# A change to a kernel

A Trainium2 kernel in Tile. Each change is traced through the code before it is run; then its result is given, and at the end why.

## The inputs

The reference program's inputs, by name, type and shape:

~~~text
x: float32 [625, 1024]
src: int32 [10000]
dst: int32 [10000]
L0_gnn_W: float32 [1024, 1024]
L0_gnn_b: float32 [1024]
L0_ffn_lin0_w: float32 [1024, 1024]
L0_ffn_lin0_b: float32 [1024]
L0_ffn_swi1_w1: float32 [1024, 1024]
L0_ffn_swi1_b1: float32 [1024]
L0_ffn_swi1_w2: float32 [1024, 1024]
L0_ffn_swi1_b2: float32 [1024]
L0_ffn_gate_w: float32 [8, 1024]
L0_ffn_exp_w1: float32 [8, 1024, 1024]
L0_ffn_exp_w3: float32 [8, 1024, 1024]
L0_ffn_exp_w2: float32 [8, 1024, 1024]
L0_ffn_sh_w1: float32 [1024, 2048]
L0_ffn_sh_w3: float32 [1024, 2048]
L0_ffn_sh_w2: float32 [2048, 1024]
L0_ffn_lin1_w: float32 [1024, 1024]
L0_ffn_lin1_b: float32 [1024]
L0_ffn_swi2_w1: float32 [1024, 1024]
L0_ffn_swi2_b1: float32 [1024]
L0_ffn_swi2_w2: float32 [1024, 1024]
L0_ffn_swi2_b2: float32 [1024]
~~~

## The kernel

This version passes the check below.

~~~python
from contextlib import ExitStack
import concourse.bass as bass
import concourse.tile as tile
from concourse import mybir
from concourse.masks import make_identity
from concourse._compat import with_exitstack
F32 = mybir.dt.float32
F32R = mybir.dt.float32r
F16 = mybir.dt.float16
I32 = mybir.dt.int32
AF = mybir.ActivationFunctionType
ALU = mybir.AluOpType
AX = mybir.AxisListType
PSUM = bass.MemoryType.PSUM
DRAM = bass.MemoryType.DRAM
N = 625
T = 125
NT = N // T
E = 10000
EC = E // T
EG = 32
NH = 313
D = 1024
KT = D // 128
C = 512
NC = D // C
CW = 256
NP = 626
HALVES = ((0, 312), (312, NP))
NE = 8
TOPK = 4
CAP = 352
SLOTS = ((0, 128), (128, 256), (256, CAP))
NS = NE * CAP
EPS = 1e-5
@with_exitstack
def gnn_moe_kernel(ctx: ExitStack, tc: tile.TileContext, x, src, dst, gnn_wT, gnn_b, col_b, gate_wT,
                   lin0_w, swi1_w1, swi1_w2, exp_w1, exp_w3, exp_w2, sh_w1, sh_w3, sh_w2,
                   lin1_w, swi2_w1, swi2_w2, out):
    nc = tc.nc
    const = ctx.enter_context(tc.tile_pool(name="const", bufs=1))
    slab = ctx.enter_context(tc.tile_pool(name="slab", bufs=1))
    raws = ctx.enter_context(tc.tile_pool(name="raws", bufs=2))
    halves = ctx.enter_context(tc.tile_pool(name="halves", bufs=2))
    work = ctx.enter_context(tc.tile_pool(name="work", bufs=2))
    small = ctx.enter_context(tc.tile_pool(name="small", bufs=2))
    dram = ctx.enter_context(tc.tile_pool(name="dram", bufs=1, space=DRAM))
    ps = ctx.enter_context(tc.tile_pool(name="ps", bufs=8, space=PSUM))
    def bank(shape):
        return ps.tile(shape, F32, tag="ps", name="ps")
    def tok(t):
        return slice(t * T, (t + 1) * T)
    def f32(ap):
        return ap.bitcast(F32)
    def split(hi, lo, v):
        nc.scalar.copy(hi, v)
        nc.vector.tensor_sub(lo, v, f32(hi))
    def product(p, pairs):
        n = len(pairs)
        for i, ((ah, al), (bh, bl)) in enumerate(pairs):
            nc.tensor.matmul(p, ah, bl, start=i == 0, stop=False)
            nc.tensor.matmul(p, ah, bh, start=False, stop=False)
            nc.tensor.matmul(p, al, bh, start=False, stop=i == n - 1)
    def cols(w, c):
        return w[:, c * CW:(c + 1) * CW].rearrange("(k p) n -> p k n", p=128)
    def rows(w, c, h):
        return w[h * 512:(h + 1) * 512, c * C:(c + 1) * C].rearrange("(k p) n -> p k n", p=128)
    def by_rows(w):
        return [rows(w, c, h) for c in range(NC) for h in range(2)]
    def by_cols(*ws):
        return [cols(w, c) for c in range(D // CW) for w in ws]
    shared = [(sh_w1[:, s * D:(s + 1) * D], sh_w3[:, s * D:(s + 1) * D], sh_w2[s * D:(s + 1) * D, :])
              for s in range(2)]
    experts = [(exp_w1[e], exp_w3[e], exp_w2[e]) for e in range(NE)]
    order = by_rows(gnn_wT) + by_cols(lin0_w) + by_cols(swi1_w1, swi1_w2)
    for w1, w3, w2 in [shared[0]] + experts + [shared[1]]:
        order += by_cols(w1, w3) + by_rows(w2)
    order += by_cols(lin1_w) + by_cols(swi2_w1, swi2_w2)
    loaded, parts, at = [], [], [0]
    def load(upto):
        while len(loaded) < min(upto, len(order)):
            w = order[len(loaded)]
            t = raws.tile([128, w.shape[1], w.shape[2]], F32, tag="raw", name="raw")
            nc.sync.dma_start(t, w)
            loaded.append(t)
    def convert(upto):
        while len(parts) < min(upto, len(order)):
            load(len(parts) + 1)
            r = loaded[len(parts)]
            hi = halves.tile(list(r.shape), F32R, tag="wh", name="wh")
            lo = halves.tile(list(r.shape), F32R, tag="wl", name="wl")
            split(hi, lo, r)
            parts.append((hi, lo))
    def weight():
        i = at[0]
        at[0] += 1
        convert(i + 1)
        load(i + 3)
        return parts[i]
    def ahead():
        convert(at[0] + 1)
        load(at[0] + 2)
    def rsqrt(v, name):
        shape = list(v.shape)
        s = small.tile(shape, F32, tag="rs_s", name="rs_s")
        nc.scalar.activation(s, v, AF.Sqrt)
        r = small.tile(shape, F32, tag="rs_r", name="rs_r")
        nc.vector.reciprocal(r, s)
        q = small.tile(shape, F32, tag="rs_q", name="rs_q")
        nc.vector.tensor_mul(q, r, r)
        nc.vector.tensor_mul(q, q, v)
        nc.vector.tensor_scalar(q, q, -0.5, 1.5, op0=ALU.mult, op1=ALU.add)
        o = const.tile(shape, F32, name=name)
        nc.vector.tensor_mul(o, r, q)
        return o
    def ln_stats(xt, mv):
        st = small.tile([T, 2, 6], F32, tag="bn", name="bn")
        for h in range(2):
            nc.vector.bn_stats(st[:, h, :], xt[:, h * 512:(h + 1) * 512])
        nc.vector.bn_aggr(mv, st.rearrange("p a b -> p (a b)"))
    def pair(shape, tag, name):
        t = slab.tile([shape[0], 2] + shape[1:], F32R, tag=tag, name=name)
        return t
    def transposed(src_t, dst, t):
        for g in range(2):
            p = bank([128, 4, T])
            for j in range(4):
                i = 4 * g + j
                nc.tensor.transpose(p[:, j, :], src_t[:, i * 128:(i + 1) * 128], ident[:T, :T])
            split(dst[:, 0, 4 * g:4 * g + 4, tok(t)], dst[:, 1, 4 * g:4 * g + 4, tok(t)], p)
    ei = const.tile([T, 2, EC], I32)
    nc.sync.dma_start(ei[:, 0, :], src.rearrange("(p c) -> p c", p=T))
    nc.sync.dma_start(ei[:, 1, :], dst.rearrange("(p c) -> p c", p=T))
    xr = slab.tile([T, NT, D], F32, tag="D", name="xr")
    for t in range(NT):
        nc.scalar.dma_start(xr[:, t, :], x[tok(t), :])
    gb = work.tile([T, D], F32, tag="gb", name="gb", bufs=1)
    nc.scalar.dma_start(gb, bass.AP(tensor=gnn_b.tensor, offset=gnn_b.offset, ap=[[0, T], [1, D]]))
    cb = const.tile([128, 6, KT], F32)
    nc.scalar.dma_start(cb, col_b)
    gw = const.tile([128, KT, NE], F32)
    nc.scalar.dma_start(gw, gate_wT)
    node = const.tile([T, N], F16)
    nc.gpsimd.iota(node, pattern=[[1, N]], base=0, channel_multiplier=0, allow_small_or_imprecise_dtypes=True)
    ef = const.tile([T, 2, EC], F32)
    nc.vector.tensor_copy(ef, ei)
    upper = const.tile([T, EC], F32)
    nc.vector.tensor_scalar(upper, ef[:, 0, :], float(NH), None, op0=ALU.is_ge)
    rmod = const.tile([T, EC], F32)
    nc.vector.scalar_tensor_tensor(rmod, upper, -float(NH), ef[:, 0, :], op0=ALU.mult, op1=ALU.add)
    digit = const.tile([T, EC], F32)
    nc.vector.tensor_scalar(digit, upper, 4095.0, 1.0, op0=ALU.mult, op1=ALU.add)
    ident = const.tile([128, 128], F32)
    make_identity(nc, ident)
    ones = const.tile([T, 1], F32)
    nc.vector.memset(ones, 1.0)
    prep = slab.tile([T, NT, 2, N + 1], F32, tag="S2", name="prep")
    raw = prep[:, :, 0, :]
    pint = prep[:, :, 1, :].bitcast(I32)
    xnT = pair([128, KT, NP], "S1", "xnT")
    mv1 = const.tile([T, NT, 2], F32)
    def layernorm_in():
        for t in range(NT):
            ln_stats(xr[:, t, :], mv1[:, t, :])
        var = const.tile([T, NT], F32, name="var1")
        nc.vector.tensor_scalar(var, mv1[:, :, 1], EPS, None, op0=ALU.add)
        return rsqrt(var, "rstd1")
    groups = [range(c, min(c + EG, EC)) for c in range(0, EC, EG)]
    for gi, g in enumerate(groups):
        pa = [bank([T, NH]) for _ in range(NT)]
        for c in g:
            oh_r = work.tile([T, NH], F16, tag="oh_r", name="oh_r", bufs=3)
            nc.vector.tensor_scalar(oh_r, node[:, :NH], rmod[:, c:c + 1], digit[:, c:c + 1],
                                    op0=ALU.is_equal, op1=ALU.mult)
            oh_c = work.tile([T, N], F16, tag="oh_c", name="oh_c", bufs=3)
            nc.vector.tensor_scalar(oh_c, node, ef[:, 1, c:c + 1], None, op0=ALU.is_equal)
            for k in range(NT):
                nc.tensor.matmul(pa[k], oh_c[:, tok(k)], oh_r, start=c == g[0], stop=c == g[-1])
            if gi == 0 and c == 12:
                rstd1 = layernorm_in()
            if gi > 0 and c - g[0] in (3, 6, 9, 12, 15)[:NT]:
                if gi == 1:
                    t = (c - g[0]) // 3 - 1
                    xn = work.tile([T, D], F32, tag="xn", name="xn", bufs=1)
                    nc.vector.tensor_scalar(xn, xr[:, t, :], mv1[:, t, 0:1], rstd1[:, t:t + 1],
                                            op0=ALU.subtract, op1=ALU.mult)
                    transposed(xn, xnT, t)
        for k in range(NT):
            nc.scalar.copy(pint[:, k, :NH], pa[k])
            nc.vector.tensor_scalar(pint[:, k, NH:], pint[:, k, :NH], 12, None, op0=ALU.logical_shift_right)
            nc.vector.tensor_scalar(pint[:, k, :NH], pint[:, k, :NH], 4095, None, op0=ALU.bitwise_and)
            if gi == 0:
                nc.vector.tensor_copy(raw[:, k, :], pint[:, k, :])
            else:
                nc.vector.tensor_add(raw[:, k, :], raw[:, k, :], pint[:, k, :])
            if gi == len(groups) - 1:
                nc.vector.tensor_add(raw[:, k, tok(k)], raw[:, k, tok(k)], ident[:T, :T])
        if gi == 0:
            ahead()
    AT = pair([T, NT, NP], "S3", "AT")
    split(AT[:, 0], AT[:, 1], raw)
    hs = pair([T, NT, D], "S2", "hs")
    for c in range(NC):
        pt = [bank([T, C]) for _ in range(NT)]
        for h in range(2):
            wh, wl = weight()
            for t in range(NT):
                for k in range(4):
                    kk = 4 * h + k
                    f, l = h == 0 and k == 0, h == 1 and k == 3
                    ah, al = xnT[:, 0, kk, tok(t)], xnT[:, 1, kk, tok(t)]
                    nc.tensor.matmul(pt[t], ah, wl[:, k, :], start=f, stop=False)
                    nc.tensor.matmul(pt[t], ah, wh[:, k, :], start=False, stop=False)
                    nc.tensor.matmul(pt[t], al, wh[:, k, :], start=False, stop=l)
            ahead()
            if c == 0 and h == 0:
                pd = bank([T, NT])
                for t in range(NT):
                    for k in range(NT):
                        nc.tensor.matmul(pd[:, t:t + 1], raw[:, k, tok(t)], ones, start=k == 0, stop=k == NT - 1)
                deg = const.tile([T, NT], F32)
                nc.vector.tensor_copy(deg, pd)
                dis = rsqrt(deg, "dis")
        for t in range(NT):
            v = work.tile([T, C], F32, tag="v", name="v")
            cs = slice(c * C, (c + 1) * C)
            nc.vector.tensor_add(v, pt[t], gb[:, cs])
            nc.vector.tensor_scalar(v, v, dis[:, t:t + 1], None, op0=ALU.mult)
            split(hs[:, 0, t, cs], hs[:, 1, t, cs], v)
    x1_d = dram.tile([N, D], F32, name="x1_d")
    XT = pair([128, KT, NP], "S1", "XT")
    nc.vector.memset(f32(XT[:, :, :, N:]), 0.0)
    xn2 = {}
    def aggregate(t):
        for c in range(NC):
            p = bank([T, C])
            cs = slice(c * C, (c + 1) * C)
            product(p, [((AT[:, 0, k, tok(t)], AT[:, 1, k, tok(t)]), (hs[:, 0, k, cs], hs[:, 1, k, cs]))
                        for k in range(NT)])
            nc.vector.scalar_tensor_tensor(xr[:, t, cs], p, dis[:, t:t + 1], xr[:, t, cs], op0=ALU.mult, op1=ALU.add)
        nc.scalar.dma_start(x1_d[tok(t), :], xr[:, t, :])
        mv = const.tile([T, 2], F32, name=f"mv2_{t}")
        ln_stats(xr[:, t, :], mv)
        var = small.tile([T, 1], F32, tag="var2", name="var2")
        nc.vector.tensor_scalar(var, mv[:, 1:2], EPS, None, op0=ALU.add)
        r = rsqrt(var, f"rstd2_{t}")
        xn = work.tile([T, D], F32, tag="xn", name="xn", bufs=1)
        nc.vector.tensor_scalar(xn, xr[:, t, :], mv[:, 0:1], r, op0=ALU.subtract, op1=ALU.mult)
        xn2[t] = xn
    for t in range(NT):
        aggregate(t)
        if t > 0:
            transposed(xn2[t - 1], XT, t - 1)
    def pairs_of(w, j, r, a, b):
        wh, wl = w
        js = slice(j * 128, (j + 1) * 128)
        return [((wh[:, k, js], wl[:, k, js]), (r[:, 0, k, a:b], r[:, 1, k, a:b])) for k in range(KT)]
    def linear(bias, r, o, between=None):
        for c in range(D // CW):
            w = weight()
            for hn, (a, b) in enumerate(HALVES):
                for j in range(2):
                    i = 2 * c + j
                    p = bank([128, b - a])
                    product(p, pairs_of(w, j, r, a, b))
                    bi = cb[:, bias, i:i + 1]
                    nc.scalar.activation(o[:, 0, i, a:b], p, AF.Identity, bias=bi)
                    nc.vector.scalar_tensor_tensor(o[:, 1, i, a:b], p, bi, f32(o[:, 0, i, a:b]),
                                                   op0=ALU.add, op1=ALU.subtract)
                if c == 0 and hn == 0 and between:
                    between()
            ahead()
    def gated(r, spans, put, bias=None, between=None):
        for c in range(D // CW):
            w1 = weight()
            gs = {}
            for j in range(2):
                for a, b in spans:
                    gs[j, a] = bank([128, b - a])
                    product(gs[j, a], pairs_of(w1, j, r, a, b))
            ahead()
            w2 = weight()
            for j in range(2):
                i = 2 * c + j
                for a, b in spans:
                    u = bank([128, b - a])
                    product(u, pairs_of(w2, j, r, a, b))
                    g = gs[j, a]
                    s = work.tile([128, max(CAP, NP - HALVES[1][0])], F32, tag="sig", name="sig")[:, :b - a]
                    if bias is None:
                        nc.scalar.activation(s, g, AF.Sigmoid)
                        nc.vector.tensor_mul(s, g, s)
                    else:
                        b1 = cb[:, bias, i:i + 1]
                        nc.scalar.activation(s, g, AF.Sigmoid, bias=b1)
                        nc.vector.scalar_tensor_tensor(s, g, b1, s, op0=ALU.add, op1=ALU.mult)
                    put(i, a, b, s, u)
            ahead()
            if between and c in between:
                between[c]()
    H0 = pair([128, KT, NP], "S2", "H0")
    linear(0, XT, H0, between=lambda: transposed(xn2[NT - 1], XT, NT - 1))
    H1 = slab.tile([128, KT, NP], F32, tag="S3", name="H1")
    H1T = pair([128, KT, NP], "S1", "H1T")
    def put_h1(i, a, b, s, u):
        nc.vector.scalar_tensor_tensor(H1[:, i, a:b], u, cb[:, 2, i:i + 1], s, op0=ALU.add, op1=ALU.mult)
        split(H1T[:, 0, i, a:b], H1T[:, 1, i, a:b], H1[:, i, a:b])
    gated(H0, HALVES, put_h1, bias=1)
    H1T_d = dram.tile([128, 2, KT, NP], F32, name="H1T_d")
    nc.scalar.dma_start(H1T_d, f32(H1T))
    def tile8(name, dt=F32):
        return const.tile([T, NT, NE], dt, name=name)
    def tile1(name):
        return const.tile([T, NT], F32, name=name)
    def over_e(v):
        return v[:, :, None].to_broadcast([T, NT, NE])
    full = [T, NT, NE, NE]
    je = const.tile([T, NE, NE], F32)
    nc.gpsimd.iota(je, pattern=[[-1, NE], [1, NE]], base=0, channel_multiplier=0,
                   allow_small_or_imprecise_dtypes=True)
    earlier = const.tile([T, NE, NE], F32)
    nc.vector.tensor_scalar(earlier, je, 0.0, None, op0=ALU.is_lt)
    kk = const.tile([T, TOPK], F32)
    nc.gpsimd.iota(kk, pattern=[[1, TOPK]], base=0, channel_multiplier=0, allow_small_or_imprecise_dtypes=True)
    eslot = const.tile([T, NE], F32)
    nc.gpsimd.iota(eslot, pattern=[[CAP, NE]], base=0, channel_multiplier=0, allow_small_or_imprecise_dtypes=True)
    spare = const.tile([T, NT, TOPK], F32)
    nc.gpsimd.iota(spare, pattern=[[T * TOPK, NT], [1, TOPK]], base=NS, channel_multiplier=TOPK,
                   allow_small_or_imprecise_dtypes=True)
    pq = const.tile([T, T], F32)
    nc.gpsimd.iota(pq, pattern=[[1, T]], base=0, channel_multiplier=-1, allow_small_or_imprecise_dtypes=True)
    before = const.tile([T, T], F16)
    nc.vector.tensor_scalar(before, pq, 0.0, None, op0=ALU.is_gt)
    ones_h = const.tile([T, T], F16)
    nc.vector.memset(ones_h, 1.0)
    Xs = dram.tile([NS + N * TOPK, D], F32, name="Xs")
    Ys = dram.tile([NS, D], F32, name="Ys")
    zero = work.tile([128, D], F32, tag="xn", name="zero", bufs=1)
    nc.gpsimd.memset(zero, 0.0)
    fills = []
    for r in range(0, NS, 128):
        fills.append(nc.scalar.dma_start(Xs[r:r + 128, :], zero))
    R = {}
    def logits():
        pl = bank([T, NT, NE])
        for t in range(NT):
            for k in range(KT):
                nc.tensor.matmul(pl[:, t, :], H1[:, k, tok(t)], gw[:, k, :], start=k == 0, stop=k == KT - 1)
        lg = tile8("lg")
        nc.vector.tensor_copy(lg, pl)
        red = tile1("red")
        nc.vector.tensor_reduce(red, lg, AX.X, ALU.max)
        nc.vector.tensor_sub(lg, lg, over_e(red))
        sc = tile8("sc")
        nc.scalar.activation(sc, lg, AF.Exp)
        tot = tile1("tot")
        nc.vector.tensor_reduce(tot, sc, AX.X, ALU.add)
        rec = tile1("rec")
        nc.vector.reciprocal(rec, tot)
        nc.vector.tensor_mul(sc, sc, over_e(rec))
        sc_j = sc[:, :, None, :].to_broadcast(full)
        sc_e = sc[:, :, :, None].to_broadcast(full)
        gt = small.tile(full, F32, tag="gt", name="gt", bufs=1)
        tie = small.tile(full, F32, tag="tie", name="tie", bufs=1)
        ea = earlier[:, None, :, :].to_broadcast(full)
        nc.vector.tensor_tensor(tie, sc_j, sc_e, ALU.is_equal)
        nc.vector.tensor_mul(tie, tie, ea)
        nc.vector.tensor_tensor(gt, sc_j, sc_e, ALU.is_gt)
        nc.vector.tensor_add(gt, gt, tie)
        rank = tile8("rank")
        nc.vector.tensor_reduce(rank, gt, AX.X, ALU.add)
        m = tile8("m")
        nc.vector.tensor_scalar(m, rank, TOPK - 0.5, None, op0=ALU.is_lt)
        nc.vector.tensor_mul(sc, sc, m)
        tot4 = tile1("tot4")
        nc.vector.tensor_reduce(tot4, sc, AX.X, ALU.add)
        rec4 = tile1("rec4")
        nc.vector.reciprocal(rec4, tot4)
        nc.vector.tensor_mul(sc, sc, over_e(rec4))
        nc.vector.tensor_mul(tie, m[:, :, None, :].to_broadcast(full), ea)
        kidx = tile8("kidx")
        nc.vector.tensor_reduce(kidx, tie, AX.X, ALU.add)
        mh = tile8("mh", F16)
        nc.vector.tensor_copy(mh, m)
        mc = tile8("mc", F16)
        nc.vector.memset(mc[:, 0, :], 0.0)
        for t in range(1, NT):
            nc.vector.tensor_add(mc[:, t, :], mc[:, t - 1, :], mh[:, t - 1, :])
        R.update(sc=sc, m=m, kidx=kidx, mh=mh, mc=mc)
    H1n = slab.tile([T, NT, D], F32, tag="D", name="H1n")
    def token_rows():
        for t in range(NT):
            for g in range(2):
                p = bank([T, C])
                for j in range(4):
                    i = 4 * g + j
                    nc.tensor.transpose(p[:, j * 128:(j + 1) * 128], H1[:, i, tok(t)], ident)
                (nc.vector.tensor_copy if g else nc.scalar.copy)(H1n[:, t, g * C:(g + 1) * C], p)
    def slots():
        m, kidx, sc = R["m"], R["kidx"], R["sc"]
        pp = bank([T, NT, NE])
        nc.tensor.matmul(pp, before, R["mh"], start=True, stop=False)
        nc.tensor.matmul(pp, ones_h, R["mc"], start=False, stop=True)
        fit = tile8("fit")
        nc.vector.tensor_scalar(fit, pp, float(CAP) - 0.5, None, op0=ALU.is_lt)
        nc.vector.tensor_mul(fit, fit, m)
        slot = tile8("slot")
        nc.vector.tensor_add(slot, pp, eslot[:, None, :].to_broadcast([T, NT, NE]))
        nc.vector.tensor_mul(slot, slot, fit)
        over = const.tile([T, NE, NT], F32, name="over")
        nc.vector.tensor_sub(over.rearrange("p e t -> p t e"), m, fit)
        some = const.tile([T, 1], F32, name="some")
        nc.vector.tensor_reduce(some, over.rearrange("p e t -> p (e t)"), AX.X, ALU.add)
        nc.vector.tensor_mul(over.rearrange("p e t -> p t e"), over.rearrange("p e t -> p t e"), sc)
        po = bank([1, 1])
        nc.tensor.matmul(po, some, ones, start=True, stop=True)
        count = const.tile([1, 1], I32, name="count")
        nc.vector.tensor_copy(count, po)
        k8 = [T, NT, TOPK, NE]
        sel = small.tile(k8, F32, tag="sel", name="sel", bufs=1)
        for t in range(NT):
            nc.vector.tensor_tensor(sel[:, t], kidx[:, t, None, :].to_broadcast([T, TOPK, NE]),
                                    kk[:, :, None].to_broadcast([T, TOPK, NE]), ALU.is_equal)
        nc.vector.tensor_mul(sel, sel, fit[:, :, None, :].to_broadcast(k8))
        tmp = small.tile(k8, F32, tag="selt", name="selt", bufs=1)
        def pick(v, name):
            o = const.tile([T, NT, TOPK], F32, name=name)
            nc.vector.tensor_mul(tmp, sel, v[:, :, None, :].to_broadcast(k8))
            nc.vector.tensor_reduce(o, tmp, AX.X, ALU.add)
            return o
        ok = const.tile([T, NT, TOPK], F32, name="ok")
        nc.vector.tensor_reduce(ok, sel, AX.X, ALU.add)
        sl = pick(slot, "sl")
        wk = pick(sc, "wk")
        get = const.tile([T, NT, TOPK], I32, name="get")
        nc.vector.tensor_copy(get, sl)
        nc.vector.tensor_scalar(ok, ok, -1.0, 1.0, op0=ALU.mult, op1=ALU.add)
        nc.vector.tensor_mul(ok, ok, spare)
        nc.vector.tensor_add(sl, sl, ok)
        to = const.tile([T, NT, TOPK], I32, name="to")
        nc.vector.tensor_copy(to, sl)
        R.update(over=over, count=count, get=get, to=to, wk=wk)
        done = []
        for t in range(NT):
            for k in range(TOPK):
                st = nc.gpsimd.indirect_dma_start(
                    out=Xs[:, :], out_offset=bass.IndirectOffsetOnAxis(ap=to[:, t, k:k + 1], axis=0),
                    in_=H1n[:, t, :], in_offset=None)
                for o in done:
                    tc.declare_no_dep(st.ins, o.ins, reason="each row has a slot of its own")
                done.append(st)
    def second(n_rows, GU, put):
        for c in range(NC):
            pt = [bank([b - a, C]) for a, b in n_rows]
            for h in range(2):
                wh, wl = weight()
                for s, (a, b) in enumerate(n_rows):
                    for k in range(4):
                        q = 4 * h + k
                        f, l = h == 0 and k == 0, h == 1 and k == 3
                        gh, gl = GU[:, 0, q, a:b], GU[:, 1, q, a:b]
                        nc.tensor.matmul(pt[s], gh, wl[:, k, :], start=f, stop=False)
                        nc.tensor.matmul(pt[s], gh, wh[:, k, :], start=False, stop=False)
                        nc.tensor.matmul(pt[s], gl, wh[:, k, :], start=False, stop=l)
                    if h == 1:
                        put(s, c, pt[s])
                ahead()
    def put_gu(GU):
        def put(i, a, b, s, u):
            nc.vector.tensor_mul(s, u, s)
            split(GU[:, 0, i, a:b], GU[:, 1, i, a:b], s)
        return put
    TOKS = [(t * T, (t + 1) * T) for t in range(NT)]
    GU = pair([128, KT, NP], "S2", "GU")
    gated(H1T, HALVES, put_gu(GU), between={0: lambda: (logits(), token_rows()), 1: slots})
    acc = slab.tile([T, NT, D], F32, tag="D", name="acc")
    second(TOKS, GU, lambda t, c, p: nc.scalar.copy(acc[:, t, c * C:(c + 1) * C], p))
    X = [None]
    def slot_rows(e):
        r = slab.tile([128, 3, D], F32, tag="S3", name="Xraw")
        nc.sync.dma_start(r[:, 0:2, :], Xs[e * CAP:e * CAP + 256, :].rearrange("(s p) d -> p s d", p=128))
        nc.sync.dma_start(r[:CAP - 256, 2, :], Xs[e * CAP + 256:(e + 1) * CAP, :])
        return r
    def slot_cols(r):
        t = pair([128, KT, CAP], "S1", "X")
        for i in range(KT):
            p = bank([128, CAP])
            for s, (a, b) in enumerate(SLOTS):
                nc.tensor.transpose(p[:, a:b], r[:b - a, s, i * 128:(i + 1) * 128], ident[:b - a, :b - a])
            split(t[:, 0, i, :], t[:, 1, i, :], p)
        return t
    def put_y(e):
        def put(s, c, p):
            a, b = SLOTS[s]
            y = work.tile([128, C], F32, tag="v", name="y")
            nc.scalar.copy(y[:b - a, :], p)
            nc.scalar.dma_start(Ys[e * CAP + a:e * CAP + b, c * C:(c + 1) * C], y[:b - a, :])
        return put
    Xe = slot_cols(slot_rows(0))
    for e in range(NE):
        GU = pair([128, KT, CAP], "S2", "GUe")
        r = slot_rows(e + 1) if e + 1 < NE else None
        gated(Xe, ((0, CAP),), put_gu(GU))
        if r is not None:
            Xe = slot_cols(r)
        else:
            H1T = pair([128, KT, NP], "S1", "H1T2")
            nc.sync.dma_start(f32(H1T), H1T_d)
        second(SLOTS, GU, put_y(e))
    v = nc.values_load(R["count"][0:1, 0:1], min_val=0, max_val=N * TOPK)
    over = R["over"]
    with tc.If(v > 0):
        with tc.For_i(0, NE) as e:
            ov = small.tile([T, NT], F32, tag="ov", name="ov", bufs=1)
            nc.vector.tensor_copy(ov, over[:, bass.ds(e, 1), :].rearrange("p a t -> p (a t)"))
            G = slab.tile([128, 2, KT, NP], F32R, tag="S2", name="GUg")
            def part(src_ap, shape):
                r_ = work.tile(shape, F32, tag="xn", name="gr", bufs=1)
                nc.sync.dma_start(r_, src_ap)
                hl = slab.tile([128, 2] + shape[1:], F32R, tag="S3", name="gw")
                h_, l_ = hl[:, 0], hl[:, 1]
                split(h_, l_, r_)
                return h_, l_
            def dyn(w, a, b, c0, c1):
                return w[bass.ds(e, 1), a:b, c0:c1].rearrange("a (k p) n -> p (a k) n", p=128)
            for i in range(KT):
                w1 = part(dyn(exp_w1, 0, D, i * 128, (i + 1) * 128), [128, KT, 128])
                gs = []
                for a, b in HALVES:
                    p = bank([128, b - a])
                    product(p, pairs_of(w1, 0, H1T, a, b))
                    gs.append(p)
                w3 = part(dyn(exp_w3, 0, D, i * 128, (i + 1) * 128), [128, KT, 128])
                for (a, b), g in zip(HALVES, gs):
                    u = bank([128, b - a])
                    product(u, pairs_of(w3, 0, H1T, a, b))
                    s = work.tile([128, max(CAP, NP - HALVES[1][0])], F32, tag="sig", name="sig")[:, :b - a]
                    nc.scalar.activation(s, g, AF.Sigmoid)
                    nc.vector.tensor_mul(s, g, s)
                    nc.vector.tensor_mul(s, u, s)
                    split(G[:, 0, i, a:b], G[:, 1, i, a:b], s)
            for c in range(NC):
                pt = [bank([T, C]) for _ in range(NT)]
                for q in range(4):
                    w2 = part(dyn(exp_w2, q * 256, (q + 1) * 256, c * C, (c + 1) * C), [128, 2, C])
                    for t in range(NT):
                        for k in range(2):
                            z = 2 * q + k
                            gh, gl = G[:, 0, z, tok(t)], G[:, 1, z, tok(t)]
                            f, l = z == 0, z == KT - 1
                            nc.tensor.matmul(pt[t], gh, w2[1][:, k, :], start=f, stop=False)
                            nc.tensor.matmul(pt[t], gh, w2[0][:, k, :], start=False, stop=False)
                            nc.tensor.matmul(pt[t], gl, w2[0][:, k, :], start=False, stop=l)
                for t in range(NT):
                    o = acc[:, t, c * C:(c + 1) * C]
                    nc.vector.scalar_tensor_tensor(o, pt[t], ov[:, t:t + 1], o, op0=ALU.mult, op1=ALU.add)
    yg = slab.tile([T, 3, D], F32, tag="S3", name="yg")
    for t in range(NT):
        for k in range(TOPK):
            y = yg[:, (t * TOPK + k) % 3, :]
            nc.gpsimd.indirect_dma_start(
                out=y, out_offset=None, in_=Ys[:, :],
                in_offset=bass.IndirectOffsetOnAxis(ap=R["get"][:, t, k:k + 1], axis=0))
            nc.vector.scalar_tensor_tensor(acc[:, t, :], y, R["wk"][:, t, k:k + 1], acc[:, t, :],
                                           op0=ALU.mult, op1=ALU.add)
    GU = pair([128, KT, NP], "S2", "GU1")
    gated(H1T, HALVES, put_gu(GU))
    MT = pair([128, KT, NP], "S1", "MT")
    nc.vector.memset(f32(MT[:, :, :, N:]), 0.0)
    def put_acc(t, c, p):
        o = acc[:, t, c * C:(c + 1) * C]
        nc.vector.tensor_add(o, p, o)
        if c == NC - 1 and t > 0:
            transposed(acc[:, t - 1, :], MT, t - 1)
    second(TOKS, GU, put_acc)
    H2 = pair([128, KT, NP], "S2", "H2")
    linear(3, MT, H2, between=lambda: transposed(acc[:, NT - 1, :], MT, NT - 1))
    x1 = slab.tile([T, NT, D], F32, tag="D", name="x1")
    nc.scalar.dma_start(x1, x1_d.rearrange("(t p) d -> p t d", p=T))
    zt = slab.tile([128, 4, NP], F32, tag="S3", name="zt")
    def put_z(i, a, b, s, u):
        z = zt[:, i % 4, :]
        nc.vector.scalar_tensor_tensor(z[:, a:b], u, cb[:, 5, i:i + 1], s, op0=ALU.add, op1=ALU.mult)
    def rows_out(c):
        def go():
            for t in range(NT):
                p = bank([T, CW])
                for j in range(2):
                    nc.tensor.transpose(p[:, j * 128:(j + 1) * 128], zt[:, (2 * c + j) % 4, tok(t)], ident)
                o = x1[:, t, c * CW:(c + 1) * CW]
                nc.vector.tensor_add(o, p, o)
                nc.scalar.dma_start(out[tok(t), c * CW:(c + 1) * CW], o)
        return go
    gated(H2, HALVES, put_z, bias=4, between={c: rows_out(c) for c in range(D // CW)})
def kernel(**inputs):
    import numpy as np
    import concourse.bacc as bacc
    from concourse.bass_utils import run_bass_kernel_spmd
    a = {k: np.asarray(v) for k, v in inputs.items()}
    f = "L0_ffn_"
    biases = ("lin0_b", "swi1_b1", "swi1_b2", "lin1_b", "swi2_b1", "swi2_b2")
    col_b = np.stack([a[f + k].reshape(KT, 128) for k in biases])
    given = {
        "x": a["x"],
        "src": a["src"],
        "dst": a["dst"],
        "gnn_wT": a["L0_gnn_W"].T,
        "gnn_b": a["L0_gnn_b"],
        "col_b": col_b.transpose(2, 0, 1),
        "gate_wT": a[f + "gate_w"].reshape(NE, KT, 128).transpose(2, 1, 0),
    }
    for k in ("lin0_w", "swi1_w1", "swi1_w2", "exp_w1", "exp_w3", "exp_w2", "sh_w1", "sh_w3", "sh_w2",
              "lin1_w", "swi2_w1", "swi2_w2"):
        given[k] = a[f + k]
    nc = bacc.Bacc("TRN2", target_bir_lowering=False, num_devices=1)
    arrays, args = {}, []
    for k, v in given.items():
        v = np.ascontiguousarray(v)
        arrays[f"in_{k}"] = v
        args.append(nc.dram_tensor(f"in_{k}", v.shape, mybir.dt.from_np(v.dtype), kind="ExternalInput").ap())
    args.append(nc.dram_tensor("out_x", (N, D), F32, kind="ExternalOutput").ap())
    with tile.TileContext(nc) as tc:
        gnn_moe_kernel(tc, *args)
    r = run_bass_kernel_spmd(nc, [arrays], core_ids=[0])
    return r.results[0]["out_x"]
~~~

## The check

Each version is built for the chip and then run in the instruction-level simulator with its race detector on. The run must end, and the outputs must be finite and agree with the reference within bounds. A version can fail by a data race, a semaphore race, a deadlock, NaN or inf, wrong values, a read of memory that it has not written, or a refusal by the build. The simulator fills memory that was never written with NaN and refuses most reads of bytes that still belong to an earlier tile. Tile gives a tile its slot at its first write; tiles of one tag take their slots in the order in which the code first writes them, while other ready work may be reordered; a deadlock over slots is found when the kernel is built.

## Change 1, to the kernel above

~~~diff
--- before.py
+++ after.py
@@ -19,6 +19,7 @@
 E = 10000
 EC = E // T
 EG = 32
+SLACK = 16
 NH = 313
 D = 1024
 KT = D // 128
@@ -33,14 +34,19 @@
 SLOTS = ((0, 128), (128, 256), (256, CAP))
 NS = NE * CAP
 EPS = 1e-5
+RAWS = 2
+def near(c):
+    first = max(0, c * T * N // E - SLACK)
+    last = min(N - 1, -(-(c + 1) * T * N // E) + SLACK)
+    return range(first // T, last // T + 1)
 @with_exitstack
-def gnn_moe_kernel(ctx: ExitStack, tc: tile.TileContext, x, src, dst, gnn_wT, gnn_b, col_b, gate_wT,
+def gnn_moe_kernel(ctx: ExitStack, tc: tile.TileContext, x, edges, spans, gnn_wT, gnn_b, col_b, gate_wT,
                    lin0_w, swi1_w1, swi1_w2, exp_w1, exp_w3, exp_w2, sh_w1, sh_w3, sh_w2,
                    lin1_w, swi2_w1, swi2_w2, out):
     nc = tc.nc
     const = ctx.enter_context(tc.tile_pool(name="const", bufs=1))
     slab = ctx.enter_context(tc.tile_pool(name="slab", bufs=1))
-    raws = ctx.enter_context(tc.tile_pool(name="raws", bufs=2))
+    raws = ctx.enter_context(tc.tile_pool(name="raws", bufs=RAWS))
     halves = ctx.enter_context(tc.tile_pool(name="halves", bufs=2))
     work = ctx.enter_context(tc.tile_pool(name="work", bufs=2))
     small = ctx.enter_context(tc.tile_pool(name="small", bufs=2))
@@ -94,12 +100,9 @@
     def weight():
         i = at[0]
         at[0] += 1
-        convert(i + 1)
-        load(i + 3)
+        convert(i + 2)
+        load(i + 2 + RAWS)
         return parts[i]
-    def ahead():
-        convert(at[0] + 1)
-        load(at[0] + 2)
     def rsqrt(v, name):
         shape = list(v.shape)
         s = small.tile(shape, F32, tag="rs_s", name="rs_s")
@@ -129,8 +132,9 @@
                 nc.tensor.transpose(p[:, j, :], src_t[:, i * 128:(i + 1) * 128], ident[:T, :T])
             split(dst[:, 0, 4 * g:4 * g + 4, tok(t)], dst[:, 1, 4 * g:4 * g + 4, tok(t)], p)
     ei = const.tile([T, 2, EC], I32)
-    nc.sync.dma_start(ei[:, 0, :], src.rearrange("(p c) -> p c", p=T))
-    nc.sync.dma_start(ei[:, 1, :], dst.rearrange("(p c) -> p c", p=T))
+    nc.sync.dma_start(ei, edges)
+    span = const.tile([T, 2, EC], F32)
+    nc.sync.dma_start(span, spans)
     xr = slab.tile([T, NT, D], F32, tag="D", name="xr")
     for t in range(NT):
         nc.scalar.dma_start(xr[:, t, :], x[tok(t), :])
@@ -150,56 +154,70 @@
     nc.vector.scalar_tensor_tensor(rmod, upper, -float(NH), ef[:, 0, :], op0=ALU.mult, op1=ALU.add)
     digit = const.tile([T, EC], F32)
     nc.vector.tensor_scalar(digit, upper, 4095.0, 1.0, op0=ALU.mult, op1=ALU.add)
+    away = const.tile([T, EC], F32)
+    nc.vector.tensor_tensor(away, ef[:, 1, :], span[:, 0, :], ALU.is_lt)
+    above = const.tile([T, EC], F32)
+    nc.vector.tensor_tensor(above, ef[:, 1, :], span[:, 1, :], ALU.is_ge)
+    nc.vector.tensor_add(away, away, above)
+    missed = const.tile([T, 1], F32)
+    nc.vector.tensor_reduce(missed, away, AX.X, ALU.add)
+    nc.vector.scalar_tensor_tensor(above, ef[:, 1, :], 1.0, away, op0=ALU.add, op1=ALU.mult)
+    nc.vector.tensor_scalar(away, above, -1.0, None, op0=ALU.add)
     ident = const.tile([128, 128], F32)
     make_identity(nc, ident)
     ones = const.tile([T, 1], F32)
     nc.vector.memset(ones, 1.0)
+    pm = bank([1, 1])
+    nc.tensor.matmul(pm, missed, ones, start=True, stop=True)
+    misses = const.tile([1, 1], I32)
+    nc.vector.tensor_copy(misses, pm)
+    xnT = pair([128, KT, NP], "S1", "xnT")
+    for t in range(NT):
+        mv = const.tile([T, 2], F32, name=f"mv1_{t}")
+        ln_stats(xr[:, t, :], mv)
+        var = small.tile([T, 1], F32, tag="var", name="var")
+        nc.vector.tensor_scalar(var, mv[:, 1:2], EPS, None, op0=ALU.add)
+        r = rsqrt(var, f"rstd1_{t}")
+        xn = work.tile([T, D], F32, tag="xn", name="xn")
+        nc.vector.tensor_scalar(xn, xr[:, t, :], mv[:, 0:1], r, op0=ALU.subtract, op1=ALU.mult)
+        transposed(xn, xnT, t)
     prep = slab.tile([T, NT, 2, N + 1], F32, tag="S2", name="prep")
     raw = prep[:, :, 0, :]
     pint = prep[:, :, 1, :].bitcast(I32)
-    xnT = pair([128, KT, NP], "S1", "xnT")
-    mv1 = const.tile([T, NT, 2], F32)
-    def layernorm_in():
-        for t in range(NT):
-            ln_stats(xr[:, t, :], mv1[:, t, :])
-        var = const.tile([T, NT], F32, name="var1")
-        nc.vector.tensor_scalar(var, mv1[:, :, 1], EPS, None, op0=ALU.add)
-        return rsqrt(var, "rstd1")
-    groups = [range(c, min(c + EG, EC)) for c in range(0, EC, EG)]
-    for gi, g in enumerate(groups):
-        pa = [bank([T, NH]) for _ in range(NT)]
-        for c in g:
-            oh_r = work.tile([T, NH], F16, tag="oh_r", name="oh_r", bufs=3)
-            nc.vector.tensor_scalar(oh_r, node[:, :NH], rmod[:, c:c + 1], digit[:, c:c + 1],
-                                    op0=ALU.is_equal, op1=ALU.mult)
-            oh_c = work.tile([T, N], F16, tag="oh_c", name="oh_c", bufs=3)
-            nc.vector.tensor_scalar(oh_c, node, ef[:, 1, c:c + 1], None, op0=ALU.is_equal)
-            for k in range(NT):
-                nc.tensor.matmul(pa[k], oh_c[:, tok(k)], oh_r, start=c == g[0], stop=c == g[-1])
-            if gi == 0 and c == 12:
-                rstd1 = layernorm_in()
-            if gi > 0 and c - g[0] in (3, 6, 9, 12, 15)[:NT]:
-                if gi == 1:
-                    t = (c - g[0]) // 3 - 1
-                    xn = work.tile([T, D], F32, tag="xn", name="xn", bufs=1)
-                    nc.vector.tensor_scalar(xn, xr[:, t, :], mv1[:, t, 0:1], rstd1[:, t:t + 1],
-                                            op0=ALU.subtract, op1=ALU.mult)
-                    transposed(xn, xnT, t)
-        for k in range(NT):
-            nc.scalar.copy(pint[:, k, :NH], pa[k])
-            nc.vector.tensor_scalar(pint[:, k, NH:], pint[:, k, :NH], 12, None, op0=ALU.logical_shift_right)
-            nc.vector.tensor_scalar(pint[:, k, :NH], pint[:, k, :NH], 4095, None, op0=ALU.bitwise_and)
-            if gi == 0:
-                nc.vector.tensor_copy(raw[:, k, :], pint[:, k, :])
-            else:
-                nc.vector.tensor_add(raw[:, k, :], raw[:, k, :], pint[:, k, :])
-            if gi == len(groups) - 1:
-                nc.vector.tensor_add(raw[:, k, tok(k)], raw[:, k, tok(k)], ident[:T, :T])
-        if gi == 0:
-            ahead()
-    AT = pair([T, NT, NP], "S3", "AT")
-    split(AT[:, 0], AT[:, 1], raw)
-    hs = pair([T, NT, D], "S2", "hs")
+    def hot_row(c):
+        o = work.tile([T, NH], F16, tag="oh_r", name="oh_r", bufs=3)
+        nc.vector.tensor_scalar(o, node[:, :NH], rmod[:, c:c + 1], digit[:, c:c + 1], op0=ALU.is_equal, op1=ALU.mult)
+        return o
+    def hot_col(col, c, k0, k1):
+        o = work.tile([T, 2 * T], F16, tag="oh_c", name="oh_c", bufs=3)[:, :(k1 - k0) * T]
+        nc.vector.tensor_scalar(o, node[:, k0 * T:k1 * T], col[:, c:c + 1], None, op0=ALU.is_equal)
+        return o
+    def unpack(k, p, add):
+        nc.scalar.copy(pint[:, k, :NH], p)
+        nc.vector.tensor_scalar(pint[:, k, NH:], pint[:, k, :NH], 12, None, op0=ALU.logical_shift_right)
+        nc.vector.tensor_scalar(pint[:, k, :NH], pint[:, k, :NH], 4095, None, op0=ALU.bitwise_and)
+        if add:
+            nc.vector.tensor_add(raw[:, k, :], raw[:, k, :], pint[:, k, :])
+        else:
+            nc.vector.tensor_copy(raw[:, k, :], pint[:, k, :])
+            nc.vector.tensor_add(raw[:, k, tok(k)], raw[:, k, tok(k)], ident[:T, :T])
+    chunks_of = [[c for c in range(EC) if k in near(c)] for k in range(NT)]
+    counts = {}
+    def count_chunk(c):
+        oh_r = hot_row(c)
+        k0, k1 = near(c)[0], near(c)[-1] + 1
+        oh_c = hot_col(ef[:, 1, :], c, k0, k1)
+        for k in near(c):
+            if k not in counts:
+                counts[k] = bank([T, NH])
+            nc.tensor.matmul(counts[k], oh_c[:, (k - k0) * T:(k - k0 + 1) * T], oh_r,
+                             start=c == chunks_of[k][0], stop=c == chunks_of[k][-1])
+        for k in near(c):
+            if c == chunks_of[k][-1]:
+                unpack(k, counts.pop(k), False)
+    hs = None
+    todo = iter(range(EC))
+    AT = dis = far = None
     for c in range(NC):
         pt = [bank([T, C]) for _ in range(NT)]
         for h in range(2):
@@ -212,21 +230,44 @@
                     nc.tensor.matmul(pt[t], ah, wl[:, k, :], start=f, stop=False)
                     nc.tensor.matmul(pt[t], ah, wh[:, k, :], start=False, stop=False)
                     nc.tensor.matmul(pt[t], al, wh[:, k, :], start=False, stop=l)
-            ahead()
-            if c == 0 and h == 0:
-                pd = bank([T, NT])
-                for t in range(NT):
-                    for k in range(NT):
-                        nc.tensor.matmul(pd[:, t:t + 1], raw[:, k, tok(t)], ones, start=k == 0, stop=k == NT - 1)
-                deg = const.tile([T, NT], F32)
-                nc.vector.tensor_copy(deg, pd)
-                dis = rsqrt(deg, "dis")
+                if c == 0:
+                    for cc in [x for _, x in zip(range(EC // (2 * NT)), todo)]:
+                        count_chunk(cc)
+        if c == 0:
+            far = nc.values_load(misses[0:1, 0:1], min_val=0, max_val=E)
+            with tc.If(far > 0):
+                for k in range(NT):
+                    for g in range(0, EC, EG):
+                        p = bank([T, NH])
+                        for cc in range(g, min(g + EG, EC)):
+                            nc.tensor.matmul(p, hot_col(away, cc, k, k + 1), hot_row(cc),
+                                             start=cc == g, stop=cc == min(g + EG, EC) - 1)
+                        unpack(k, p, True)
+            pd = bank([T, NT])
+            for t in range(NT):
+                for k in range(NT):
+                    nc.tensor.matmul(pd[:, t:t + 1], raw[:, k, tok(t)], ones, start=k == 0, stop=k == NT - 1)
+            deg = const.tile([T, NT], F32)
+            nc.vector.tensor_copy(deg, pd)
+            dis = rsqrt(deg, "dis")
+            AT = pair([T, NT, NP], "S3", "AT")
+            split(AT[:, 0], AT[:, 1], raw)
+            hs = pair([T, NT, D], "S2", "hs")
         for t in range(NT):
             v = work.tile([T, C], F32, tag="v", name="v")
             cs = slice(c * C, (c + 1) * C)
             nc.vector.tensor_add(v, pt[t], gb[:, cs])
             nc.vector.tensor_scalar(v, v, dis[:, t:t + 1], None, op0=ALU.mult)
             split(hs[:, 0, t, cs], hs[:, 1, t, cs], v)
+    with tc.If(far > 0):
+        for t in range(NT):
+            for c in range(NC):
+                p = bank([T, C])
+                cs = slice(c * C, (c + 1) * C)
+                for k in range(NT):
+                    nc.tensor.matmul(p, AT[:, 1, k, tok(t)], hs[:, 0, k, cs], start=k == 0, stop=k == NT - 1)
+                nc.vector.scalar_tensor_tensor(xr[:, t, cs], p, dis[:, t:t + 1], xr[:, t, cs],
+                                               op0=ALU.mult, op1=ALU.add)
     x1_d = dram.tile([N, D], F32, name="x1_d")
     XT = pair([128, KT, NP], "S1", "XT")
     nc.vector.memset(f32(XT[:, :, :, N:]), 0.0)
@@ -235,16 +276,18 @@
         for c in range(NC):
             p = bank([T, C])
             cs = slice(c * C, (c + 1) * C)
-            product(p, [((AT[:, 0, k, tok(t)], AT[:, 1, k, tok(t)]), (hs[:, 0, k, cs], hs[:, 1, k, cs]))
-                        for k in range(NT)])
+            for k in range(NT):
+                for i in (1, 0):
+                    nc.tensor.matmul(p, AT[:, 0, k, tok(t)], hs[:, i, k, cs], start=k == 0 and i == 1,
+                                     stop=k == NT - 1 and i == 0)
             nc.vector.scalar_tensor_tensor(xr[:, t, cs], p, dis[:, t:t + 1], xr[:, t, cs], op0=ALU.mult, op1=ALU.add)
         nc.scalar.dma_start(x1_d[tok(t), :], xr[:, t, :])
         mv = const.tile([T, 2], F32, name=f"mv2_{t}")
         ln_stats(xr[:, t, :], mv)
-        var = small.tile([T, 1], F32, tag="var2", name="var2")
+        var = small.tile([T, 1], F32, tag="var", name="var")
         nc.vector.tensor_scalar(var, mv[:, 1:2], EPS, None, op0=ALU.add)
         r = rsqrt(var, f"rstd2_{t}")
-        xn = work.tile([T, D], F32, tag="xn", name="xn", bufs=1)
+        xn = work.tile([T, D], F32, tag="xn", name="xn")
         nc.vector.tensor_scalar(xn, xr[:, t, :], mv[:, 0:1], r, op0=ALU.subtract, op1=ALU.mult)
         xn2[t] = xn
     for t in range(NT):
@@ -269,7 +312,6 @@
                                                    op0=ALU.add, op1=ALU.subtract)
                 if c == 0 and hn == 0 and between:
                     between()
-            ahead()
     def gated(r, spans, put, bias=None, between=None):
         for c in range(D // CW):
             w1 = weight()
@@ -278,7 +320,6 @@
                 for a, b in spans:
                     gs[j, a] = bank([128, b - a])
                     product(gs[j, a], pairs_of(w1, j, r, a, b))
-            ahead()
             w2 = weight()
             for j in range(2):
                 i = 2 * c + j
@@ -295,12 +336,16 @@
                         nc.scalar.activation(s, g, AF.Sigmoid, bias=b1)
                         nc.vector.scalar_tensor_tensor(s, g, b1, s, op0=ALU.add, op1=ALU.mult)
                     put(i, a, b, s, u)
-            ahead()
             if between and c in between:
                 between[c]()
     H0 = pair([128, KT, NP], "S2", "H0")
     linear(0, XT, H0, between=lambda: transposed(xn2[NT - 1], XT, NT - 1))
-    H1 = slab.tile([128, KT, NP], F32, tag="S3", name="H1")
+    S3 = slab.tile([128, KT * (NP + 128 + NE)], F32, tag="S3", name="S3")
+    H1 = S3[:, :KT * NP].rearrange("p (k n) -> p k n", k=KT)
+    igw = S3[:, KT * NP:].rearrange("p (k n) -> p k n", k=KT)
+    nc.gpsimd.tensor_copy(igw[:, :, 128:], gw)
+    for k in range(KT):
+        nc.gpsimd.tensor_copy(igw[:, k, :128], ident)
     H1T = pair([128, KT, NP], "S1", "H1T")
     def put_h1(i, a, b, s, u):
         nc.vector.scalar_tensor_tensor(H1[:, i, a:b], u, cb[:, 2, i:i + 1], s, op0=ALU.add, op1=ALU.mult)
@@ -335,19 +380,31 @@
     nc.vector.memset(ones_h, 1.0)
     Xs = dram.tile([NS + N * TOPK, D], F32, name="Xs")
     Ys = dram.tile([NS, D], F32, name="Ys")
-    zero = work.tile([128, D], F32, tag="xn", name="zero", bufs=1)
+    zero = work.tile([128, D], F32, tag="xn", name="zero")
     nc.gpsimd.memset(zero, 0.0)
     fills = []
     for r in range(0, NS, 128):
         fills.append(nc.scalar.dma_start(Xs[r:r + 128, :], zero))
     R = {}
-    def logits():
-        pl = bank([T, NT, NE])
+    temps = work.tile([T, D], F32, tag="gb", name="temps", bufs=1)
+    def part8(at, shape):
+        _, a, b, c = shape
+        return temps[:, at:at + a * b * c].rearrange("p (a b c) -> p a b c", a=a, b=b)
+    H1n = slab.tile([T, NT, D], F32, tag="D", name="H1n")
+    lg = tile8("lg")
+    def token_rows():
         for t in range(NT):
-            for k in range(KT):
-                nc.tensor.matmul(pl[:, t, :], H1[:, k, tok(t)], gw[:, k, :], start=k == 0, stop=k == KT - 1)
-        lg = tile8("lg")
-        nc.vector.tensor_copy(lg, pl)
+            for n, ks in enumerate((range(0, 3), range(3, 6), range(6, 8))):
+                p = bank([T, len(ks), 128 + NE])
+                for k in ks:
+                    nc.tensor.matmul(p[:, k - ks[0], :], H1[:, k, tok(t)], igw[:, k, :], start=True, stop=True)
+                o = H1n[:, t, ks[0] * 128:(ks[-1] + 1) * 128].rearrange("p (k f) -> p k f", f=128)
+                (nc.vector.tensor_copy if n == 2 else nc.scalar.copy)(o, p[:, :, :128])
+                g = lg[:, t, :] if n == 0 else small.tile([T, NE], F32, tag="lgp", name="lgp")
+                nc.vector.tensor_reduce(g, p[:, :, 128:].rearrange("p k e -> p e k"), AX.X, ALU.add)
+                if n:
+                    nc.vector.tensor_add(lg[:, t, :], lg[:, t, :], g)
+    def route():
         red = tile1("red")
         nc.vector.tensor_reduce(red, lg, AX.X, ALU.max)
         nc.vector.tensor_sub(lg, lg, over_e(red))
@@ -360,8 +417,7 @@
         nc.vector.tensor_mul(sc, sc, over_e(rec))
         sc_j = sc[:, :, None, :].to_broadcast(full)
         sc_e = sc[:, :, :, None].to_broadcast(full)
-        gt = small.tile(full, F32, tag="gt", name="gt", bufs=1)
-        tie = small.tile(full, F32, tag="tie", name="tie", bufs=1)
+        gt, tie = part8(0, full), part8(320, full)
         ea = earlier[:, None, :, :].to_broadcast(full)
         nc.vector.tensor_tensor(tie, sc_j, sc_e, ALU.is_equal)
         nc.vector.tensor_mul(tie, tie, ea)
@@ -387,15 +443,6 @@
         for t in range(1, NT):
             nc.vector.tensor_add(mc[:, t, :], mc[:, t - 1, :], mh[:, t - 1, :])
         R.update(sc=sc, m=m, kidx=kidx, mh=mh, mc=mc)
-    H1n = slab.tile([T, NT, D], F32, tag="D", name="H1n")
-    def token_rows():
-        for t in range(NT):
-            for g in range(2):
-                p = bank([T, C])
-                for j in range(4):
-                    i = 4 * g + j
-                    nc.tensor.transpose(p[:, j * 128:(j + 1) * 128], H1[:, i, tok(t)], ident)
-                (nc.vector.tensor_copy if g else nc.scalar.copy)(H1n[:, t, g * C:(g + 1) * C], p)
     def slots():
         m, kidx, sc = R["m"], R["kidx"], R["sc"]
         pp = bank([T, NT, NE])
@@ -417,12 +464,12 @@
         count = const.tile([1, 1], I32, name="count")
         nc.vector.tensor_copy(count, po)
         k8 = [T, NT, TOPK, NE]
-        sel = small.tile(k8, F32, tag="sel", name="sel", bufs=1)
+        sel = part8(640, k8)
         for t in range(NT):
             nc.vector.tensor_tensor(sel[:, t], kidx[:, t, None, :].to_broadcast([T, TOPK, NE]),
                                     kk[:, :, None].to_broadcast([T, TOPK, NE]), ALU.is_equal)
         nc.vector.tensor_mul(sel, sel, fit[:, :, None, :].to_broadcast(k8))
-        tmp = small.tile(k8, F32, tag="selt", name="selt", bufs=1)
+        tmp = part8(800, k8)
         def pick(v, name):
             o = const.tile([T, NT, TOPK], F32, name=name)
             nc.vector.tensor_mul(tmp, sel, v[:, :, None, :].to_broadcast(k8))
@@ -464,7 +511,6 @@
                         nc.tensor.matmul(pt[s], gl, wh[:, k, :], start=False, stop=l)
                     if h == 1:
                         put(s, c, pt[s])
-                ahead()
     def put_gu(GU):
         def put(i, a, b, s, u):
             nc.vector.tensor_mul(s, u, s)
@@ -472,7 +518,7 @@
         return put
     TOKS = [(t * T, (t + 1) * T) for t in range(NT)]
     GU = pair([128, KT, NP], "S2", "GU")
-    gated(H1T, HALVES, put_gu(GU), between={0: lambda: (logits(), token_rows()), 1: slots})
+    gated(H1T, HALVES, put_gu(GU), between={0: lambda: (token_rows(), route()), 1: slots})
     acc = slab.tile([T, NT, D], F32, tag="D", name="acc")
     second(TOKS, GU, lambda t, c, p: nc.scalar.copy(acc[:, t, c * C:(c + 1) * C], p))
     X = [None]
@@ -515,7 +561,7 @@
             nc.vector.tensor_copy(ov, over[:, bass.ds(e, 1), :].rearrange("p a t -> p (a t)"))
             G = slab.tile([128, 2, KT, NP], F32R, tag="S2", name="GUg")
             def part(src_ap, shape):
-                r_ = work.tile(shape, F32, tag="xn", name="gr", bufs=1)
+                r_ = work.tile(shape, F32, tag="xn", name="gr")
                 nc.sync.dma_start(r_, src_ap)
                 hl = slab.tile([128, 2] + shape[1:], F32R, tag="S3", name="gw")
                 h_, l_ = hl[:, 0], hl[:, 1]
@@ -555,16 +601,17 @@
                     o = acc[:, t, c * C:(c + 1) * C]
                     nc.vector.scalar_tensor_tensor(o, pt[t], ov[:, t:t + 1], o, op0=ALU.mult, op1=ALU.add)
     yg = slab.tile([T, 3, D], F32, tag="S3", name="yg")
-    for t in range(NT):
-        for k in range(TOPK):
-            y = yg[:, (t * TOPK + k) % 3, :]
-            nc.gpsimd.indirect_dma_start(
-                out=y, out_offset=None, in_=Ys[:, :],
-                in_offset=bass.IndirectOffsetOnAxis(ap=R["get"][:, t, k:k + 1], axis=0))
-            nc.vector.scalar_tensor_tensor(acc[:, t, :], y, R["wk"][:, t, k:k + 1], acc[:, t, :],
-                                           op0=ALU.mult, op1=ALU.add)
+    def collect(ts):
+        for t in ts:
+            for k in range(TOPK):
+                y = yg[:, (t * TOPK + k) % 3, :]
+                nc.gpsimd.indirect_dma_start(
+                    out=y, out_offset=None, in_=Ys[:, :],
+                    in_offset=bass.IndirectOffsetOnAxis(ap=R["get"][:, t, k:k + 1], axis=0))
+                nc.vector.scalar_tensor_tensor(acc[:, t, :], y, R["wk"][:, t, k:k + 1], acc[:, t, :],
+                                               op0=ALU.mult, op1=ALU.add)
     GU = pair([128, KT, NP], "S2", "GU1")
-    gated(H1T, HALVES, put_gu(GU))
+    gated(H1T, HALVES, put_gu(GU), between={0: lambda: collect([0]), 1: lambda: collect([1, 2]), 2: lambda: collect([3, 4])})
     MT = pair([128, KT, NP], "S1", "MT")
     nc.vector.memset(f32(MT[:, :, :, N:]), 0.0)
     def put_acc(t, c, p):
@@ -602,8 +649,9 @@
     col_b = np.stack([a[f + k].reshape(KT, 128) for k in biases])
     given = {
         "x": a["x"],
-        "src": a["src"],
-        "dst": a["dst"],
+        "edges": np.stack([a[k].reshape(EC, T) for k in ("src", "dst")]).transpose(2, 0, 1),
+        "spans": np.tile(np.float32([[near(c)[0] * T for c in range(EC)],
+                                     [(near(c)[-1] + 1) * T for c in range(EC)]]), (T, 1, 1)),
         "gnn_wT": a["L0_gnn_W"].T,
         "gnn_b": a["L0_gnn_b"],
         "col_b": col_b.transpose(2, 0, 1),
~~~

### Trace

1. Inventory, in diff order.
- `SLACK`, `RAWS`, `near`; arguments `edges`, `spans`.
- `weight()` converts one part further; `ahead` goes.
- `ei` is one DMA; new `span`, `away`, `above`, `missed`, `misses`, bank `pm`.
- First layernorm moves ahead of counting; tag `xn` gets 2 buffers.
- Counting by nearby chunks, run inside the `c == 0` trip of the hs loop, plus two `tc.If(far > 0)`.
- `aggregate` drops AT's low part.
- `S3` tile holds `H1` and `igw`; `token_rows` also makes logits.
- `temps` on tag `gb` replaces four small tiles.
- `collect` is spread over a `gated`; the host builds `edges`, `spans`.

2. Weight rotation. At i=0, `convert(i + 2)` makes parts 0 and 1, and `load(i + 2 + RAWS)` loads raws 0 to 3. Raws 2 and 3 take the slots of 0 and 1, whose reading splits precede them. At i=1, part 2 takes the slot of part 0. Is part 0 still to be read? In `gated`, all w1 products precede `w2 = weight()`; in `linear`, `second` and the hs loop each part is spent before the next call. Two slots per tag are enough; at the end both counts are capped by `len(order)`.

3. Host data. `reshape(EC, T)` stacked is (2,80,125), transposed to (125,2,80), matching `ei`. `np.tile` of a float32 (2,80) by `(T, 1, 1)` gives (125,2,80), matching `span`. Chunk c holds edges 125c to 125c+124.

4. `near`. c=0: first 0, last 8+16=24, so tile 0. c=13: first 85, last 110+16=126, tiles 0 and 1. c=18: first 124, still tiles 0 and 1; c=19: first 132, tile 1. c=79: last is capped at 624, tile 4. A chunk spans about 41 nodes, so never three tiles; the `[T, 2 * T]` one-hot holds it. Tile 1 runs c=13 to 34.

5. Could packed digits overflow? Tile 1 collects 22 chunks, 2750 edges, below 4096; 2750·4096 is 11.3 million, under 2^24. Fallback groups are 32 chunks, 4000 edges. Exact in fp32.

6. Are far edges counted once? `away` is 0 or 1, `above = (dst+1)*away`, then minus 1: dst for a miss, -1 otherwise. -1 matches no node. The near path cannot match a miss, since its columns span only the near tiles. So any dst order gives the right count, through the If when required.

7. All chunks used? `EC // (2 * NT)` is 8, ten visits make 80. `zip(range(8), todo)` exhausts the range first, so no chunk is swallowed. Each k's start and stop fall on the ends of `chunks_of[k]`, and `unpack(..., False)` writes all 626 columns of `raw[:, k]`, then the diagonal. Every k is written before `pd` or the If reads it.

8. PSUM. Tiles are whole banks. During `c == 0`, five `pt` plus at most two counts live: 7 of 8. A new count is opened only while one other is open. At the If, counts are gone; `p` rotates in three banks, then `pd`. The `pt` banks wait on `dis`, which needs only `pd`, so no circle. Interleaved groups lie in separate banks, so the bank-wide clearing of written bits by a starting matmul, as the Trainium skill's page on PSUM states it, cannot touch another group.

9. Slab order. S2: `prep`, then `hs`; `pd` and `split(AT...)` read `raw` before the first `hs` write. S1: `xnT` before `XT`, whose memset follows the last hs matmul. S3: `AT`, whose readers end in `aggregate`, before the `igw` copies. `AT`, `dis`, `hs` are assigned in the `c == 0` trip before they are used.

10. `aggregate` without the low part: are values lost? Counts at far==0 are normally tiny integers, exact in the high half; the low half is then zero. The far branch adds low times hs high into `xr`, with the same `dis` factor. The Trainium skill does not say how many bits float32r keeps; only a count of hundreds or more could matter.

11. `xn` with two buffers: `aggregate(t)` writes, then `transposed(xn2[t - 1])` reads; both fit. `zero` and `gr` reuse the tag later.

12. `S3` tile: 8·762·4 = 24384 bytes, below AT's 25040. `igw[:, :, 128:]` is [128,8,8] like `gw`; `[:, k, :128]` takes `ident`. GpSimd touches only SBUF here. `H1` columns to 626 are written by `put_h1`.

13. `token_rows`: `[T, 3, 136]` is 1632 bytes of a 2048-byte bank. Each matmul starts and stops on disjoint columns, so the cleared bits of its neighbours lose no data. H1 times identity gives the rows; the last eight columns give each k's logit part, reduced over k. n=0 writes `lg[:, t, :]`, n=1 and 2 add. Together k=0 to 7, and `route()` follows.

14. `temps`: 0–320, 320–640, 640–800, 800–960, within 1024 and disjoint. `gb`'s last reader is the v loop, earlier. `sel` and `tmp` are fully written before reading.

15. `collect` covers t = 0, then 1, 2, then 3, 4, before `second` updates `acc`. `yg` takes S3 after the loop's tiles; `zt` follows.

16. Space, in bytes per partition. Slabs 40064+40960+25040+20480 = 126544; halves 32768; raws 16384; work 4096+8192+1920+1536+4096+2816 = 22656; small about 480; const about 10430. Sum about 209260 against about 212,800. Is growth the danger? `xn` adds 4096 and const about 1.6 thousand, while the four small tiles free 3840 and `oh_c` about 2300. The total does not rise over the passing version.

17. The If bodies: `far` is loaded once on the engines and used twice; `misses` is written by a VectorE copy before. Raw and xr writes and AT reads inside are tile accesses that Tile tracks, with bank and one-hot slots free at entry.

18. Weighing. No step reached a failure. The riskiest access is the counting interleaved with five open `pt` banks and the S2 handover from `raw` to `hs`; `split(AT[:, 0], AT[:, 1], raw)` ahead of the first hs write closes the latter, and seven of eight banks the former. Residual doubt lies in the tight space and the If. The forecast is a pass.

Verdict before the run: it passes the check (chance of passing: 80 in 100).

### Result

The version deadlocked.

~~~text
DeadlockException: Deadlock detected!
Tile XT_3283 (needed by I-3284, InstMemset from kernel.py::273) is waiting for a slot of tag 'S1' of pool 'slab' (bufs=1); all of that tag's slots are held by xnT_124.
Tile wh_3120 (needed by I-3122, InstTensorCopy from kernel.py::62) is waiting for a slot of tag 'wh' (without tag= or offset=, a tile's tag is its name) of pool 'halves' (bufs=2); all of that tag's slots are held by wh_3054, wh_597.
Tile v_3034 (needed by I-3035, InstTensorTensor from kernel.py::259) is waiting for a slot of tag 'v' (without tag= or offset=, a tile's tag is its name) of pool 'work' (bufs=2); all of that tag's slots are held by v_3024, v_3029.
Tile ps_907 (needed by I-906, BassTileConditionalBlock from kernel.py::238) is waiting for a slot of tag 'ps' (without tag= or offset=, a tile's tag is its name) of pool 'ps' (bufs=8); only 3 of that tag's slots are held (by ps_293, ps_294, ps_295), but this control-flow block can't start until as many are free as its body uses.
Tile raw_3124 (needed by I-3125, InstDMACopy from kernel.py::90) is waiting for a slot of tag 'raw' (without tag= or offset=, a tile's tag is its name) of pool 'raws' (bufs=2); all of that tag's slots are held by raw_3058, raw_601.
If the tiles on a line above must be live at the same time, raise bufs= for their tag or give some of them another tag.
  line 670, in kernel: with tile.TileContext(nc) as tc:
~~~

## Trying a fix

The blocked line that starts the circle is ps_907: the block of `with tc.If(far > 0):` needs as many free `ps` banks as its body uses, and ps_293 to ps_295 are held. Likely those are `pt[2]` to `pt[4]`: `v` has two buffers, v_3024 and v_3029, which wait for `dis`. `dis` comes from `pd`, traced after the block, and `pd` needs `raw` from it. The body takes `p = bank([T, NH])` fifteen times (5 tiles, 3 groups), so it asks for more than the five free banks; step 8's three rotating banks do not suffice. The wh, raw and XT lines follow from the blocked block. A repair must let the block start beside five open `pt`: one bank, taken once in the body. The second If comes after every `v` read and needs no such change.

~~~diff
--- before.py
+++ after.py
@@ -237,7 +237,7 @@
             far = nc.values_load(misses[0:1, 0:1], min_val=0, max_val=E)
             with tc.If(far > 0):
+                p = bank([T, NH])
                 for k in range(NT):
                     for g in range(0, EC, EG):
-                        p = bank([T, NH])
                         for cc in range(g, min(g + EG, EC)):
                             nc.tensor.matmul(p, hot_col(away, cc, k, k + 1), hot_row(cc),
~~~

The block now uses one bank, and at least three are free with all five `pt` open, so it can start; `pd`, `dis` and the `v` loop follow. Each group starts its bank afresh, and Tile makes that start wait for the copy in `unpack`. No space is added. The second If may ask for all eight banks, but the earlier holders drain without it. A numeric or space fault hidden by the deadlock is the remaining doubt. Chance of passing: 77 in 100.

The patched version passed the check.

The run confirms that with one bank in the body the first If can start; it was not made on a chip. The patch cures the fault for the check. It gives up overlap among the If's 15 groups: each start in the shared bank waits for the previous `nc.scalar.copy(pint[:, k, :NH], p)`. The second If still takes ten banks and needed no change. Whether the run took either branch is not shown.

## Why change 1 failed

A conditional is scheduled as one unit, so the slots that its body takes for tiles first written in it must be free before it starts, as the message says; a slot whose release depends on the block's own result can never be among them. How the builder turns 15 tiles of an eight-slot tag into a demand is not printed. Before the change no conditional stood between the open `pt` banks and `dis`.

On a chip. The build stops while the instructions are being ordered, so no program exists and nothing reaches a chip.

The trace in hindsight. Step 8 went wrong: "`p` rotates in three banks, then `pd`. The `pt` banks wait on `dis`, which needs only `pd`, so no circle." It treated the If body as straight-line code whose tiles take slots one by one. The step also cut the chain short: `pd` reads `raw`, which `unpack(k, p, True)` writes inside the If, so `dis` waits for the block.

Step 17 repeated it: "bank and one-hot slots free at entry" was asserted without a count, although step 8 had just put five `pt` in use. Step 18 then took the bank risk as closed by "seven of eight banks", a count that leaves out the If's own tiles.

Step 16 left a margin of about 3,500 bytes with `const` and `small` only estimated; the patched version adds no space and passed, so this did not decide the result.

To carry over. When a control-flow block such as a `tc.If` is placed between the first writes of pool tiles and the code that releases them, compare, for each tag, what its body takes with the slots free at entry, and check whether the release of a held slot depends on the block or on work that must follow it. A body may take more tiles than its tag has slots, as the second If does, if the holders drain without the block.
